# A change to a kernel

A Trainium2 kernel in raw Bass. Each change is traced through the code before it is run; then its result is given, and at the end why.

## The inputs

From the reference program:

~~~python
kernel_name = 'mk_audio_tower_d2_tok_audfeat768_r4_dc8526'
~~~

The reference program's inputs, by name, type and shape:

~~~text
x: float32 [16, 750, 192]
L0_tok_gamma: float32 [192]
L0_tok_beta: float32 [192]
L0_tok_w: float32 [192]
L0_tok_b: float32 [1]
L0_attn_log_lambda: float32 [192, 16]
L0_attn_Wd: float32 [192, 192]
L0_attn_bd: float32 [192]
L0_attn_WB: float32 [16, 192]
L0_attn_WC: float32 [16, 192]
L0_attn_Wout: float32 [192, 3072]
L0_attn_bout: float32 [192]
L0_ffn_gate_w: float32 [192, 16]
L0_ffn_gate_b: float32 [16]
L0_ffn_bias: float32 [16]
L0_ffn_Wu: float32 [16, 192, 128]
L0_ffn_bu: float32 [16, 128]
L0_ffn_Wg: float32 [16, 192, 128]
L0_ffn_bg: float32 [16, 128]
L0_ffn_Wd: float32 [16, 128, 192]
L0_ffn_bd: float32 [16, 192]
L0_ffn_sWu: float32 [192, 128]
L0_ffn_sbu: float32 [128]
L0_ffn_sWg: float32 [192, 128]
L0_ffn_sbg: float32 [128]
L0_ffn_sWd: float32 [128, 192]
L0_ffn_sbd: float32 [192]
L1_attn_w_qkv: float32 [576, 192]
L1_attn_b_qkv: float32 [576]
L1_attn_w_proj: float32 [192, 192]
L1_attn_b_proj: float32 [192]
L1_ffn_ln_w: float32 [192]
L1_ffn_w_router: float32 [192, 16]
L1_ffn_wi: float32 [16, 192, 768]
L1_ffn_wo: float32 [16, 768, 192]
~~~

## The kernel

This version passes the check below. Parts that the changes do not touch are left out, as marked.

~~~python
from contextlib import ExitStack
import concourse.bass as bass
from concourse import mybir
F32 = mybir.dt.float32
BF16 = mybir.dt.bfloat16
F32R = mybir.dt.float32r
I32 = mybir.dt.int32
U32 = mybir.dt.uint32
ALU = mybir.AluOpType
ACT = mybir.ActivationFunctionType
AX = mybir.AxisListType.X
NB, N_IN, D = 16, 750, 192
S = 525
T = NB * S
TP, TT = 105, 5
DS = D + 2
OFF = 512 - (S + 1) // 2
CUT = ((0, 512 - OFF), (512 - OFF, S))
KC, KT = 96, 2
def semaphores(nc, ctx, prefix):
    mine = []
    def sem(name):
        mine.append(nc.alloc_semaphore(prefix + name))
        return mine[-1]
# ... lines 25 to 30 left out
    def __init__(self, eng, sem, per=0, turn=0):
        self.eng, self.sem, self.base, self.n, self.per = eng, sem, turn * per, 0, per
# ... lines 33 to 39 left out
    def wait(self, back=0):
# ... lines 41 to 52 left out
NS, NU, NA = 16, 24, 128
NH = D - NA
def scan_constants(nc, ctx):
    sb = lambda name, shape, dt=F32: ctx.enter_context(nc.sbuf_tensor("ab_" + name, shape, dt))
    return {
        "ident": sb("ident", [128, 128]), "wdT": sb("wdT", [KC, KT, 256]), "wbcT": sb("wbcT", [KC, KT, 128]),
        "woutT": sb("woutT", [128, NU, D]), "nlam": sb("nlam", [128, NU]), "bdc": sb("bdc", [128, 2]),
        "bo": sb("bo", [TP, D]), "sel": sb("sel", [96, NU, 128], BF16),
    }
def token_selection(nc, x, gamma, beta, w, b0, score_d, h0, loglam, wd, bd, wb, wc, wout, bout, W):
    P, G = 125, N_IN // 125
    NP, RP, RS = NB // 2, 4, 2
    PER_S, PER_R = 3 + RSQRT_STEPS + 4, 3
    with ExitStack() as ctx:
        sb = lambda name, shape, dt=F32: ctx.enter_context(nc.sbuf_tensor("a_" + name, shape, dt))
        sem = semaphores(nc, ctx, "a_")
        xt = sb("xt", [P, 2 * RP, G, DS])
        prod = sb("prod", [P, 2, G * D])
        gam, bet, wr, bb = sb("gam", [P, D]), sb("bet", [P, D]), sb("wr", [P, D]), sb("bb", [P, 1])
# ... lines 72 to 80 left out
        both, over, place, base = sb("both", [P, G]), sb("over", [P, G]), sb("place", [P, G]), sb("base", [P, 1])
# ... lines 82 to 93 left out
        wd_n, wout_n = sb("wd_n", [KC, 2, D]), sb("wout_n", [KC, 2, D * NS])
        wb_n, wc_n = sb("wb_n", [NS, D]), sb("wc_n", [NS, D])
        w_hi = sb("w_hi", [KC, 2, NS // 2, 128])
        ll, la = sb("ll", [128, NU]), sb("la", [128, NU])
        pW = ctx.enter_context(nc.psum_tensor("a_pW", [128, 2, 512], F32))
        s_w, s_id0, s_id, s_wT, s_wTc, s_lam = (sem(n) for n in ("s_w", "s_id0", "s_id", "s_wT", "s_wTc", "s_lam"))
        NW = 1 + 2 + NU
        block = ctx.enter_context(nc.Block())
        @block.sync
        def _(sp):
            def weights():
# ... lines 105 to 108 left out
                sp.dma_start(ll[:, 0:NS], loglam[0:NA, :]).then_inc(s_w, 16)
                two = loglam[NA:D, :].rearrange("e (j t) -> t e j", t=2)
                for t in range(2):
                    sp.dma_start(ll[64 * t:64 * t + 64, NS:NU], two[t], allow_slow_non_contiguous=True).then_inc(s_w, 16)
                    sp.dma_start(W["bdc"][64 * t:64 * t + 64, 1:2], bd[NA:D].rearrange("(e a) -> e a", a=1)).then_inc(s_w, 16)
                sp.dma_start(W["bdc"][:, 0:1], bd[0:NA].rearrange("(e a) -> e a", a=1)).then_inc(s_w, 16)
                sp.dma_start(W["bo"][:, :], bout.rearrange("(a d) -> a d", a=1).broadcast_to([TP, D])).then_inc(s_w, 16)
# ... lines 116 to 123 left out
            for dst, src in ((gam, gamma), (bet, beta), (wr, w)):
                sp.dma_start(dst[:, :], src.rearrange("(a d) -> a d", a=1).broadcast_to([P, D])).then_inc(s_const, 16)
            sp.dma_start(bb[:, :], b0.rearrange("(a d) -> a d", a=1).broadcast_to([P, 1])).then_inc(s_const, 16)
            for m in range(1, RP - 1):
                rows(m)
            for m in range(NP):
# ... lines 130 to 136 left out
                sp.dma_start(srow[:, mine, :].rearrange("p q n -> p (q n)"),
                             score_d[2 * m:2 * m + 2].rearrange("(a q) n -> a (q n)", a=1).broadcast_to([P, 2 * N_IN]))\
# ... lines 139 to 141 left out
                elif m + RP - 2 < NP:
                    rows(m + RP - 2)
        @block.scalar
        def _(act):
# ... lines 146 to 159 left out
            def turned(n):
                act.wait_ge(s_wT, n + 1)
                if n == 0:
                    act.activation(W["wdT"][:, :, 0:D], pW[0:KC, 0, 0:2 * D].rearrange("p (c d) -> p c d", c=KT), ACT.Copy)
                    ins = act.activation(W["wdT"][:, :, D:256],
                                         pW[0:KC, 0, 0:2 * D].rearrange("p (c d) -> p c d", c=KT)[:, :, NA:D], ACT.Copy)
                elif n < 3:
                    c = n - 1
                    for g in range(3):
                        act.activation(W["wbcT"][:, c, 32 * g:32 * g + NS], pW[0:KC, n % 2, 0:NS], ACT.Copy)
                    ins = act.activation(W["wbcT"][:, c, 96:96 + NS], pW[0:KC, n % 2, NS:2 * NS], ACT.Copy)
                else:
                    ins = act.activation(W["woutT"][:, n - 3, :], pW[:, n % 2, 0:D], ACT.Copy)
# ... lines 173 to 194 left out
        def _(pool):
# ... lines 196 to 199 left out
            ident, sel = W["ident"], W["sel"]
            pool.memset(ident[:, :], 0.0).then_inc(s_id0, 1)
            pool.memset(sel[:, :, :], 0.0).then_inc(s_id0, 1)
            pool.memset(W["wbcT"][:, :, :], 0.0).then_inc(s_id0, 1)
# ... lines 204 to 206 left out
            for g in range(3):
                pool.wait_ge(s_id, 1 + 2 * g)
                m = sel[32 * g:32 * g + 32, 0:NS, :]
                pool.affine_select(out=m, in_=m, compare_op=ALU.not_equal, fill=1.0, base=0,
                                   pattern=[[-1, NS], [0, 128]], channel_multiplier=1).then_inc(s_id, 1)
                pool.wait_ge(s_id, 2 + 2 * g)
                m = sel[32 * g:32 * g + 32, NS:NU, :].rearrange("p j (t e) -> p j t e", t=2)
                pool.affine_select(out=m, in_=m, compare_op=ALU.not_equal, fill=1.0, base=0,
                                   pattern=[[-2, NS // 2], [-1, 2], [0, NH]], channel_multiplier=1).then_inc(s_id, 1)
            pool.wait_ge(s_w, 16 * 11)
            for r in range(2):
                pool.wait_ge(s_id, 7 + r)
                pool.tensor_copy(w_hi[:, r, :, :].rearrange("p j (t e) -> p (j t) e", t=2),
                                 wout_n[:, r, :].rearrange("p (d n) -> p n d", n=NS)[:, :, NA:D]).then_inc(s_id, 1)
            last_row = pool.to_reg(T - 1)
            for b in range(NB):
                slot = b % (2 * RP)
                pool.wait_ge(s_dest, b + 1)
                for g in range(G):
                    pool.indirect_dma_start(h0, bass.IndirectOffsetOnAxis(ap=dest[:, slot, g:g + 1], axis=0),
# ... lines 227 to 231 left out
        def _(pe):
            pe.wait_ge(s_id, 9)
            pe.wait_ge(s_w, 16 * 11)
            ident = W["ident"]
            w4 = wout_n[:, :, :].rearrange("p c (d n) -> p c n d", n=NS)
            for n in range(NW):
# ... lines 238 to 245 left out
                elif n < 3:
                    c = n - 1
                    pe.transpose(bank[0:KC, 0:NS], wb_n[:, c * KC:(c + 1) * KC], ident[0:NS, 0:NS])
                    ins = pe.transpose(bank[0:KC, NS:2 * NS], wc_n[:, c * KC:(c + 1) * KC], ident[0:NS, 0:NS])
                else:
                    u = n - 3
                    for r in range(2):
                        rows = w4[:, r, u, 0:NA] if u < NS else w_hi[:, r, u - NS, :]
# ... lines 254 to 256 left out
        def _(dve):
# ... lines 258 to 264 left out
            pre.after(v.tensor_tensor(cst[:, :], cst[:, :], bb[:, :], ALU.add))
            pre.after(v.memset(base[:, :], 0.5 * N_IN))
            def scores(m):
# ... lines 268 to 274 left out
                v.tensor_tensor(prod[:, :, :].rearrange("p q (g d) -> p (q g) d", g=G), x3,
                                gw[:, :].rearrange("p (a d) -> p a d", a=1).broadcast_to([P, 2 * G, D]), ALU.mult)\
# ... lines 277 to 330 left out
            v.scalar_tensor_tensor(W["nlam"][:, :], ll[:, :], -1.0, la[:, :], ALU.mult, ALU.subtract)
def at(turn, per, n):
    return turn * per + (CREDIT + n)
# ... lines 334 to 349 left out
def ssm(nc, h0, W, ct_d, h1, load_later):
    H0W, H1W = 263, S - 263
    HALF = [(0, H0W), (H0W, S)]
    RING = 4
    LAG = 2
    FS = 9
    GU, NG = 4, NU // 4
    FRONT_AT = {2 * s + 1: s for s in range(FS)}
    ACT_LAG, DVE_LAG = 4, 3
# ... lines 359 to 364 stand in the diff
        ps = lambda name, shape: ctx.enter_context(nc.psum_tensor("b_" + name, shape, F32))
        sem = semaphores(nc, ctx, "b_")
        ident, wdT, wbcT, woutT = W["ident"], W["wdT"], W["wbcT"], W["woutT"]
        nlam, bdc, bo, sel = W["nlam"], W["bdc"], W["bo"], W["sel"]
        h = sb("h", [TP, 2, TT, DS])
        hb = sb("hb", [TP, 2, TT, D])
        ho = sb("ho", [TP, 2, TT, D])
        xn = sb("xn", [TP, TT, D])
        xT = sb("xT", [KC, KT, S])
        za, zr, zl = sb("za", [128, 2, H0W]), sb("zr", [128, 2, H0W]), sb("zl", [128, 2, H0W])
        delta = sb("delta", [128, 2, 2, S])
        bs = sb("bs", [96, 2, S], BF16)
# ... lines 377 to 382 stand in the diff
        pA = ps("pA", [TP, 3, 512])
# ... lines 384 to 389 stand in the diff
        s = {n: sem("q_" + n) for n in names}
        s_aa = sem("s_aa")
        block = ctx.enter_context(nc.Block())
        v, a = nc.vector, nc.scalar
        def batches(eng, body):
            for k in range(2):
                body(k, 0, k, k == 0, False)
# ... lines 397 to 402 left out
        def _(sp):
            rows = lambda x, b: x[bass.ds(b * S, S), :].rearrange("(t p) d -> p t d", p=TP)
            for k in range(2):
                sp.dma_start(h[:, k, :, :], rows(h0, k)).then_inc(s_h[k], 16)
            def body(b, i, k, first, last, load):
                sp.wait_ge(s_ct[k], i * 32 + 32)
                for g in range(NG):
                    if not load and g in LATER_AT[k]:
                        load_later(sp, LATER_AT[k][g])
# ... lines 412 to 426 stand in the diff
                        sp.wait_ge(s["xn"], at(b, 1, 1))
                        sp.wait_ge(s["hb"], at(b, 1, 1))
                        sp.dma_start(h[:, k, :, :], rows(h0, b + 2)).then_inc(s_h[k], 16)
            def store(b, k):
                sp.wait_ge(s["fin"], at(b, 3, 3))
                sp.dma_start(rows(h1, b), ho[:, k, :, :]).then_inc(s_out[k], 16)
            for k in range(2):
# ... lines 434 to 442 left out
        def cb_count(g):
            return sum(16 if q * GU < NS else 32 for q in range(g % 3, g + 1, 3))
        CB_ALL = [cb_count(3 + q) for q in range(3)]
        @block.gpsimd
        def _(pool):
            for n in ("ys", "hb", "delta", "fin"):
                pool.sem_inc(s[n], CREDIT)
            def biased(b, i, k, c):
# ... lines 451 to 454 left out
                ins = pool.tensor_tensor(hb[:, k, 2 * c:2 * c + n, :], h[:, k, 2 * c:2 * c + n, 0:D],
                                         bo[:, :].rearrange("p (a d) -> p a d", a=1).broadcast_to([TP, n, D]), ALU.add)
                if c == 2:
                    ins.then_inc(s["hb"], 1)
            def step_width(b, k, step):
                q, half = (step - 3) // 2, (step - 3) % 2
                lo, hi = HALF[half]
                pool.wait_ge(s["ln"], at(b, 4, step - 2))
                pool.tensor_tensor(delta[:, k, q, lo:hi], zr[:, half, 0:hi - lo], zl[:, half, 0:hi - lo], ALU.add)\
                    .then_inc(s["delta"], 1)
# ... lines 465 to 470 left out
            def body(b, i, k, first, last):
                for u in range(NU):
                    g = u // GU
                    if u % GU == 0:
                        pool.wait_ge(s_cb[g % 3], b * CB_ALL[g % 3] + cb_count(g))
                    pool.wait_ge(s["hs"], at(b, NU, u + 1))
                    pool.wait_ge(s["wo"], at(b, NU, u + 1 - RING))
                    pool.tensor_tensor(ys[:, u % RING, :], hs[:, u % RING, :], cb[:, g % 3, u % GU, :],
# ... lines 479 to 481 left out
                    if not last and 3 <= FRONT_AT.get(u - DVE_LAG, FS) < 7:
# ... lines 483 to 492 left out
        def front_act(b, i, k, step, ln_ready=None):
            n = b * 1
            a_eng = nc.scalar
            a_eng.wait_ge(s["front"], at(b, FS, step + 1))
            if step < 3:
                if step == 1:
                    dst = xT[:, :, 4 * TP:S]
                    src = pF[0:KC, 0:2 * TP].rearrange("p (c l) -> p c l", c=2)
                else:
                    dst, src = xT[:, step // 2, 0:4 * TP], pF[0:KC, 0:4 * TP]
                a_eng.activation(dst, src, ACT.Copy).then_inc(s["faR"], 1)
            elif step < 7:
                q, half = (step - 3) // 2, (step - 3) % 2
                w = HALF[half][1] - HALF[half][0]
                if step == 3:
                    a_eng.wait_ge(s["delta"], at(b, 4, 0))
                else:
                    a_eng.wait_ge(s["delta"], at(b, 4, step - 4))
                a_eng.activation(za[:, half, 0:w], pF[:, 0:w], ACT.Abs, bias=bdc[:, q:q + 1]).then_inc(s_aa, 1)
                a_eng.activation(zr[:, half, 0:w], pF[:, 0:w], ACT.Relu, bias=bdc[:, q:q + 1]).then_inc(s["faR"], 1)
                base = b * 8 + 2 * (step - 3)
                a_eng.wait_ge(s_aa, base + 1)
                a_eng.activation(za[:, half, 0:w], za[:, half, 0:w], ACT.Exp, scale=-1.0).then_inc(s_aa, 1)
                a_eng.wait_ge(s_aa, base + 2)
                a_eng.activation(zl[:, half, 0:w], za[:, half, 0:w], ACT.Ln, bias=1.0).then_inc(s["ln"], 1)
            else:
# ... lines 519 to 529 stand in the diff
                half = step - 7
                lo, hi = HALF[half]
                a_eng = nc.scalar
                a_eng.wait_ge(s["bR"], at(b, 2, half + 1))
# ... lines 534 to 540 stand in the diff
            for t in range(TT):
                ins = nc.scalar.activation(xn[:, t, :], h[:, k, t, 0:D], ACT.Identity, bias=h[:, k, t, D + 1:D + 2],
                                           scale=h[:, k, t, D:D + 1])
            ins.then_inc(s["xn"], 1)
        def out_act(b, i, k):
            a_eng = nc.scalar
            a_eng.wait_ge(s["wo"], at(b, NU, NU))
            a_eng.wait_ge(s_out[k], i * 16)
            for c in range(3):
                n = 2 if c < 2 else 1
                a_eng.activation(ho[:, k, 2 * c:2 * c + n, :], pA[:, c, 0:n * D].rearrange("p (t d) -> p t d", t=n),
                                 ACT.Copy).then_inc(s["ev"], 1)
        @block.scalar
        def _(act):
            for n in ("faR", "b1", "b2", "ln", "ae", "xn", "ev"):
# ... lines 556 to 558 left out
            for step in range(FS):
                front_act(0, 0, 0, step)
                front_act_late(0, 0, 0, step)
            def body(b, i, k, first, last):
                for u in range(NU):
                    q = 0 if u < NS else 1
                    if u == 0:
                        act.wait_ge(s["delta"], at(b, 4, 4))
                    act.wait_ge(s["hs"], at(b, NU, u + 1 - RING))
                    act.activation(ae[:, u % RING, :], delta[:, k, q, :], ACT.Exp, scale=nlam[:, u:u + 1])\
                        .then_inc(s["ae"], 1)
# ... lines 570 to 581 left out
        def front_pe(b, i, k, step):
# ... lines 583 to 585 left out
            pe.wait_ge(s["faR"], at(b, FS, step))
            if step < 3:
# ... lines 588 to 591 left out
                for c, t, col in tiles:
                    ins = pe.transpose(pF[0:KC, col:col + TP], xn[:, t, c * KC:(c + 1) * KC], ident[0:TP, 0:TP])
            else:
                if step == 8:
                    pe.wait_ge(s["bR"], at(b, 2, 1))
                half = (step - 3) % 2
                lo, hi = HALF[half]
                for c in range(KT):
                    lhs = wdT[:, c, 128 * ((step - 3) // 2):][:, 0:128] if step < 7 else wbcT[:, c, :]
                    ins = pe.matmul(pF[:, 0:hi - lo], lhs, xT[:, c, lo:hi], start=(c == 0), stop=(c == KT - 1))
            ins.then_inc(s["front"], 1)
        @block.tensor
        def _(pe):
            for n in ("front", "B", "wo"):
                pe.sem_inc(s[n], CREDIT)
            for step in range(FS):
                front_pe(0, 0, 0, step)
# ... lines 609 to 615 stand in the diff
            def project(b, u):
                pe.wait_ge(s["ys"], at(b, NU, u + 1))
                for t in range(TT):
                    if u == 0 and t % 2 == 0:
                        pe.wait_ge(s["ev"], at(b, 3, t // 2 - 2))
                    into = pA[:, t // 2, (t % 2) * D:(t % 2 + 1) * D]
                    ins = pe.matmul(into, ys[:, u % RING, t * TP:(t + 1) * TP], woutT[:, u % NU, :],
                                    start=(u == 0 and t % 2 == 0), stop=(u % NU == NU - 1), skip_group_check=True)
                ins.then_inc(s["wo"], 1)
            for u in range(2):
# ... lines 626 to 634 stand in the diff
                    if u in FRONT_AT and not last:
                        front_pe(b + 1, i + k, 1 - k, FRONT_AT[u])
            batches(pe, body)
            for u in range(NU - LAG, NU):
                project(NB - 1, u)
        def front_dve(b, i, k, step):
            dve = nc.vector
            if step >= 7:
                half = step - 7
                lo, hi = HALF[half]
                dve.wait_ge(s["b1"], at(b, 2, half + 1))
                v.tensor_tensor(br[:, 0:hi - lo], pF[0:96, 0:hi - lo], bs[:, k, lo:hi], ALU.subtract)\
                    .then_inc(s["bR"], 1)
        def front_dve_late(b, i, k, step):
            dve = nc.vector
            if step >= 7:
                half = step - 7
                lo, hi = HALF[half]
                dve.wait_ge(s["b2"], at(b, 2, half + 1))
                v.tensor_tensor(bs[64:96, k, lo:hi], br[64:96, 0:hi - lo], b2[64:96, 0:hi - lo],
                                ALU.subtract)\
                    .then_inc(s["bs"], 1)
                dve.wait_ge(s["bs"], at(b, 2, half + 1))
        @block.vector
        def _(dve):
            for n in ("bR", "bs", "bm", "hs"):
                dve.sem_inc(s[n], CREDIT)
# ... lines 662 to 680 stand in the diff
                            front_dve_late(b + 1, i + k, 1 - k, FRONT_AT[u - DVE_LAG - 1])
                        if FRONT_AT.get(u - 2, 0) >= 7:
                            front_dve(b + 1, i + k, 1 - k, FRONT_AT[u - 2])
            batches(dve, body)
def dense_loads(nc, keep, wu, wg, swu, swg):
    E, HID, KA, KB = 16, 128, 128, D - 128
    EA = E + 1
    spare = keep.enter_context(nc.sbuf_tensor("cw_spare", [128, 13 * 4 * TP + EA * D], F32))
    raw = [spare[:, n * EA * HID:(n + 1) * EA * HID].rearrange("p (e n) -> p e n", e=EA) for n in range(4)]
    sem = semaphores(nc, keep, "cw_")
    s_raw = [sem(f"s_raw{n}") for n in range(5)]
    early = {"spare": spare, "raw": raw, "s_raw": s_raw}
    def load(sp, part):
# ... lines 694 to 700 left out
    early["load"] = load
    return early
def dense_experts(nc, early, keep, h1, gate_w, gate_b, bias, wu, bu, wg, bg, wd, bd, swu, sbu, swg, sbg, swd, sbd, wt_d, h2,
# ... lines 704 to 715 left out
    FS = 5
# ... lines 717 to 722 left out
    s_raw = early["s_raw"]
# ... lines 724 to 726 left out
    spare = early["spare"]
    wb = spare[:, 0:EA * N].rearrange("p (e n) -> p e n", e=EA)
    raws = [early["raw"][0], early["raw"][1], early["raw"][2], early["raw"][3],
            spare[:, GROUPS[3][0] * N:GROUPS[3][0] * N + EA * D].rearrange("p (e n) -> p e n", e=EA)]
    with keep, ExitStack() as ctx:
        sb = lambda name, shape, dt=F32: ctx.enter_context(nc.sbuf_tensor("c_" + name, shape, dt))
        ps = lambda name, shape: ctx.enter_context(nc.psum_tensor("c_" + name, shape, F32))
        sem = semaphores(nc, ctx, "c_")
# ... lines 735 to 761 left out
        pDQ, pF = ps("pD", [128, 3, 512]), ps("pF", [128, 512])
# ... lines 763 to 785 left out
        bank = lambda c, pair: (2 * c + pair) % 3
# ... lines 787 to 792 left out
        def _(sp):
            row = lambda x: x.rearrange("(a d) -> a d", a=1)
            for c in range(2):
                sp.dma_start(h[:, c, :, :], tiles(h1, c)).then_inc(s_h[c], 16)
# ... lines 797 to 800 left out
            sp.dma_start(gb_s[:, :], row(gate_b).broadcast_to([TP, E])).then_inc(s_w, 16)
            sp.dma_start(bi_s[:, :], row(bias).broadcast_to([TP, E])).then_inc(s_w, 16)
# ... lines 803 to 807 left out
            def weights(c, groups):
# ... lines 809 to 812 left out
                for g in groups:
                    lo, hi = GROUPS[g]
                    sp.wait_ge(s["ac"], at(c, EA, hi - EA))
                    src = wt_d[c, lo:hi, :].rearrange("(a e) n -> a (e n)", a=1)
                    sp.dma_start(wb[:, lo:hi, :].rearrange("p e n -> p (e n)"),
                                 src.broadcast_to([HID, (hi - lo) * N])).then_inc(s_wb[g], 16)
# ... lines 819 to 825 left out
            def body(c, i, k, last):
# ... lines 827 to 830 left out
                sp.dma_start(y[:, c % YR, :, :], tiles(h1, c)).then_inc(s_y[c % YR], 16)
# ... lines 832 to 836 left out
            def rows(c):
                if c < NC:
                    sp.wait_ge(s["xn1"], at(c - 2, 1, 1))
                    sp.dma_start(h[:, c % 2, :, :], tiles(h1, c)).then_inc(s_h[c % 2], 16)
            sp.dma_start(K["bv"][:, :], row(b_qkv[2 * D:3 * D]).broadcast_to([TP, D])).then_inc(s_bq, 16)
            sp.wait_ge(s_k0, 6)
            for j in range(4):
                src = b_qkv[0:2 * D].rearrange("(g j d) -> j d g", j=4, d=HD)[j]
                sp.dma_start(K["bqk"][HP * j:HP * j + HD, :], src, allow_slow_non_contiguous=True).then_inc(s_bq, 16)
# ... lines 846 to 917 left out
        def front_pe(c, i, k, step):
            pe = nc.tensor
            if step < 2:
# ... lines 921 to 925 left out
                for t in range(CT):
                    ins = pe.transpose(pF[:, t * TP:(t + 1) * TP], xn[:, t, step * KA:(step + 1) * KA],
                                       ident[0:TP, 0:TP])
            elif step == 2:
                pe.wait_ge(s["xT"], at(c, 2, 2))
                for t in range(CT):
                    for cc in range(KT):
                        ins = pe.matmul(pF[0:TP, t * E:(t + 1) * E], xT[:, k, cc, t * TP:(t + 1) * TP],
                                        gw_s[:, cc, :], start=(cc == 0), stop=(cc == KT - 1))
            elif step == 3:
                pe.wait_ge(s["w"], at(c, 1, 1))
                for t in range(CT):
                    ins = pe.transpose(pF[0:EA, t * TP:(t + 1) * TP], w[:, k, t, :], ident[0:TP, 0:TP])
# ... lines 939 to 947 left out
        def _(pe):
# ... lines 949 to 954 left out
            for step in range(2, FS - 1):
                front_pe(0, 0, 0, step)
            pe.wait_ge(s["wT"], at(0, 1, 1))
            for n in range(2):
                ins = pe.transpose(pF[:, n * EA:(n + 1) * EA], bn[:, n, :], ident[0:EA, 0:EA])
# ... lines 960 to 999 left out
            def body(c, i, k, last):
                for e in range(EA):
                    if e < EA - 1:
                        up_gate(c, k, e + 1)
                    elif last < 2:
                        up_gate(c + 1, 1 - k, 0)
                    if e == 1:
                        front_pe(c, i, k, FS - 1)
                    if e > 0:
                        down(c, k, e - 1)
                    elif c > 0:
# ... lines 1011 to 1016 left out
        def front_act(c, i, k, step):
            act = nc.scalar
            if step in (0, 1):
                act.wait_ge(s["front"], at(c, FS, step + 1))
                act.activation(xT[:, k, step, :], pF[:, 0:N], ACT.Copy).then_inc(s["xT"], 1)
            elif step == 3:
                act.wait_ge(s["front"], at(c, FS, 4))
                act.activation(wT[:, :], pF[0:EA, 0:N], ACT.Copy).then_inc(s["wT"], 1)
        def x_high(c, k):
# ... lines 1026 to 1028 left out
            act.activation(xp[HI][:, k, :, :], xT[:, k, :, :], ACT.Copy).then_inc(s["xh"], 1)
        def normalise(c, k, t):
            act = nc.scalar
            if t == 0:
                act.wait_ge(s["stat"], at(c, 1, 1))
                act.wait_ge(s["front"], at(c, FS, -3))
            ins = act.activation(xn[:, t, 0:D], h[:, k, t, :], ACT.Identity, bias=nb_[:, t:t + 1], scale=rs[:, t:t + 1])
            if t == CT - 1:
                ins.then_inc(s["xn1"], 1)
                act.wait_ge(s["xn1"], at(c, 1, 1))
                act.activation(xn[:, :, D:2 * KA], xn[:, :, KA:D], ACT.Copy).then_inc(s["xn"], 1)
# ... lines 1040 to 1054 left out
        def _(act):
            for n in ("xn1", "xn", "xT", "wT", "su", "exp", "xh", "hi", "zn"):
                act.sem_inc(s[n], CREDIT)
            def high_part(n):
                act.wait_ge(s_raw[n], 64 if n in (2, 3) else 32)
                act.activation(highs[n][:, :, :], raws[n][:, :, :], ACT.Copy).then_inc(s_hi, 1)
# ... lines 1061 to 1071 left out
            act.activation(bc[:, :, :], pF[:, 0:2 * EA].rearrange("p (n e) -> p n e", n=2), ACT.Copy)\
# ... lines 1073 to 1076 left out
            def body(c, i, k, last):
                for e in range(EA):
# ... lines 1079 to 1084 left out
                    act.activation(ap[HI][:, r, :], ac[:, r, :], ACT.Copy).then_inc(s["hi"], 1)
# ... lines 1086 to 1100 left out
        def statistics(c, i, k, part, st):
# ... lines 1102 to 1109 left out
            elif part == 1:
# ... lines 1111 to 1117 left out
            elif part == 2:
# ... lines 1119 to 1124 left out
        def result_statistics(c, part, st):
# ... lines 1126 to 1132 left out
            elif part == 1:
# ... lines 1134 to 1140 left out
            elif part == 2:
# ... lines 1142 to 1156 left out
        def ranks(st, x, n, steps=range(5)):
            shape = [TP, CT, n, n]
            mine = x.rearrange("p t (e a) -> p t e a", a=1).broadcast_to(shape)
            theirs = x.rearrange("p t (a f) -> p t a f", a=1).broadcast_to(shape)
            a, b = c1[:, :, 0:n, 0:n], c2[:, :, 0:n, 0:n]
            tr = tri[:, 0:n, 0:n].rearrange("p (a e) f -> p a e f", a=1).broadcast_to(shape)
            for step in steps:
                if step == 0:
                    st.after(v.tensor_tensor(a, theirs, mine, ALU.is_gt))
                elif step == 1:
                    st.after(v.tensor_tensor(b, theirs, mine, ALU.is_equal))
                elif step == 2:
                    st.after(v.tensor_tensor(b, b, tr, ALU.mult))
                elif step == 3:
# ... lines 1171 to 1173 left out
        def route(c, k, part, st):
            dve = nc.vector
            wide = lambda x, n=E: x[:, :].rearrange("p (t a) -> p t a", a=1).broadcast_to([TP, CT, n])
            flat = lambda x: x[:, :].rearrange("p (a e) -> p a e", a=1).broadcast_to([TP, CT, E])
            if part == 0:
                dve.wait_ge(s["front"], at(c, FS, 3))
                st.after(v.tensor_tensor(lg[:, :, :], pF[0:TP, 0:CT * E].rearrange("p (t e) -> p t e", t=CT),
# ... lines 1181 to 1183 left out
            elif part == 1:
# ... lines 1185 to 1191 left out
            elif part < 4:
                ranks(st, gs[:, :, :], G, range(2) if part == 2 else range(2, 5))
            elif part == 4:
                st.after(v.tensor_scalar(gm[:, :, :], rk[:, :, 0:G], 3.5, -3.0e38, ALU.is_gt, ALU.mult))
                pair = sm[:, :, :].rearrange("p t (g a) -> p t g a", a=2)
                st.after(v.tensor_tensor(pair, pair, gm[:, :, :].rearrange("p t (g a) -> p t g a", a=1)
                                         .broadcast_to([TP, CT, G, 2]), ALU.add))
            elif part < 10:
                ranks(st, sm[:, :, :], E, (part - 5,))
            else:
                st.after(v.tensor_scalar(rk[:, :, :], rk[:, :, :], 3.5, 2.5, ALU.is_lt, ALU.mult))
                dve.wait_ge(s["front"], at(c, FS, -FS - 1))
# ... lines 1204 to 1214 left out
        def _(dve):
# ... lines 1216 to 1272 left out
            def body(c, i, k, last):
                st = Steps(dve, s_ro, RP, c + 1)
                sv = Steps(dve, s_va, VP, c + 2)
                for e in range(EA):
                    if e < EA - 1:
                        hidden(c, k, e + 1)
                    elif last < 2:
# ... lines 1280 to 1310 left out
NHD, HD, HG = 12, 16, 3
# ... lines 1312 to 1315 left out
def attention_inputs(nc, xn_d, qk_d, vq_d, K):
    v = nc.vector
    with ExitStack() as both:
        xT = both.enter_context(nc.sbuf_tensor("ef_xT", [KC, NB, KT, S], BF16))
        vb = both.enter_context(nc.sbuf_tensor("ef_vb", [TP, NB, TT, D], F32))
        with ExitStack() as ctx:
            sb = lambda name, shape, dt=F32: ctx.enter_context(nc.sbuf_tensor("e_" + name, shape, dt))
            sem = semaphores(nc, ctx, "e_")
            ps = lambda name, shape, dt=F32: ctx.enter_context(nc.psum_tensor("e_" + name, shape, dt))
# ... lines 1325 to 1336 left out
            def _(sp):
                def load(b, i, k):
# ... lines 1339 to 1342 left out
                for k in range(2):
                    load(k, 0, k)
                def turn(b, i, k, last):
                    if b + 2 < NB:
                        load(b + 2, i + 1, k)
# ... lines 1348 to 1354 left out
            def _(pe):
# ... lines 1356 to 1366 left out
                def body(b, i, k, last):
                    pe.wait_ge(s["xT"], at(b, 1, 1))
                    for r in range(3):
# ... lines 1370 to 1372 left out
                        for lo, hi in CUT:
                            for c in range(KT):
                                ins = pe.matmul(pQ[:, r, OFF + lo:OFF + hi], K["wcT"][:, c, r * 128:(r + 1) * 128],
# ... lines 1376 to 1389 left out
            def _(act):
                for n in ("xT", "y"):
                    act.sem_inc(s[n], CREDIT)
                def columns(b, i, k):
                    act.wait_ge(s["tr"], at(b, 1, 1))
                    for c in range(KT):
                        ins = nc.scalar.activation(
                            xT[:, b, c, :].rearrange("p (t l) -> p t l", t=TT),
                            pT[:, c, 0:TT * (TP + 1)].rearrange("p (t l) -> p t l", t=TT)[:, :, 0:TP], ACT.Copy)
                    ins.then_inc(s["xT"], 1)
                columns(0, 0, 0)
                def body(b, i, k, last):
                    for r in range(3):
                        act.wait_ge(s["qk"], at(b, 3, r + 1))
                        act.wait_ge(s["max"], at(b, 3, r - 2))
                        nc.scalar.activation(y[:, r, :], pQ[:, r, OFF:OFF + S], ACT.Identity,
# ... lines 1406 to 1465 left out
                st0.after(v.scalar_tensor_tensor(K["cs"][:, :], K["sc"][:, 3:4], HD ** -0.5, K["sc"][:, 4:5],
                                                 ALU.mult, ALU.mult))
                st0.after(v.reciprocal(K["csi"][:, :], K["cs"][:, :]))
        with ExitStack() as ctx:
            sb = lambda name, shape, dt=F32: ctx.enter_context(nc.sbuf_tensor("f_" + name, shape, dt))
            sem = semaphores(nc, ctx, "f_")
            ps = lambda name, shape, dt=F32: ctx.enter_context(nc.psum_tensor("f_" + name, shape, dt))
# ... lines 1473 to 1545 left out
    sb = lambda name, shape, dt=F32: ctx.enter_context(nc.sbuf_tensor("k_" + name, shape, dt))
# ... lines 1547 to 1556 left out
QM, QR = 512, S - 512
NT = 17
ST = 20
def heads_apart(pool, sem, mask, n=1):
# ... lines 1561 to 1574 left out
def attention_heads(nc, scratch, K, O, wi_r, wo_r):
# ... lines 1576 to 1578 left out
    with ExitStack() as ctx:
        sb = lambda name, shape, dt=F32: ctx.enter_context(nc.sbuf_tensor("g_" + name, shape, dt))
        sem = semaphores(nc, ctx, "g_")
        RING, NQ = 4, HG * NT
# ... lines 1583 to 1600 left out
        def _(sp):
            def load(b, i, k):
# ... lines 1603 to 1649 left out
                    pool.tensor_tensor(stt[:, k, 0, c:c + 1], raw[:, k, c:c + 1], K["cs"][:, 0:1],
                                       ALU.mult).then_inc(s["mn"], 1)
# ... lines 1652 to 1657 left out
            pe.sem_inc(s["S"], CREDIT)
# ... lines 1659 to 1677 left out
        def _(act):
            act.sem_inc(s["exp"], CREDIT)
            act.wait_ge(s_i, 4)
            cs = act.alloc_register("g_cs")
# ... lines 1682 to 1720 left out
    with ExitStack() as ctx:
        sb = lambda name, shape, dt=F32: ctx.enter_context(nc.sbuf_tensor("h_" + name, shape, dt))
        sem = semaphores(nc, ctx, "h_")
        TN = HG * NT // 3
        W = 4 * 4 * QR + QR
# ... lines 1726 to 1825 left out
        def _(pe):
# ... lines 1827 to 1868 left out
            def rest(b, k, g, rows):
# ... lines 1870 to 1876 left out
                ins = pe.matmul(pR[:, 16 * QR:W], kt[:, k, g, :, :].rearrange("p j e -> p (j e)"), qk[:, k, g, QM:S],
# ... lines 1878 to 1895 left out
            def body(b, i, k, first, last):
                for n in range(TN):
                    if n + 1 < TN:
                        fill(b, i, k, n + 1)
                    elif last < 2:
# ... lines 1901 to 1903 left out
                    elif not first:
# ... lines 1905 to 1913 left out
        def _(act):
            for n in ("E", "Er"):
                act.sem_inc(s[n], CREDIT)
            cs = act.alloc_register("h_cs")
            act.reg_load(cs, K["cs"][0:1, 0:1].bitcast(I32))
# ... lines 1919 to 1921 left out
            def body(b, i, k, last):
                for n in range(TN):
                    act.wait_ge(s["S"], at(b, TN, n + 1))
                    act.wait_ge(s["P"], at(b, TN, n + 1 - EXR))
                    nc.scalar.activation(ex[:, (b * TN + n) % EXR, :], pS[:, (n + k) % 2, :, :].rearrange("p t l -> p (t l)"),
                                         ACT.Exp, scale=cs).then_inc(s["E"], 1)
                    if n - 1 in REST:
# ... lines 1929 to 1931 left out
                        nc.scalar.activation(exr[:, :], pR[:, 0:W], ACT.Exp, scale=cs).then_inc(s["Er"], 1)
# ... lines 1933 to 2019 left out
    sb = lambda name, shape, dt=F32: keep.enter_context(nc.sbuf_tensor("m_" + name, shape, dt))
    return sb("ident", [128, 128]), sb("wi_r", [128, 2, 768]), sb("wo_r", [128, 6, D]), sb("chunk", [1, 2, NCH], I32)
NCH, CROWS = 48, 256
def switch_experts(nc, O, O_held, keep, ident, wi_r, wo_r, chunk, K, b_proj, h2, ln_w, w_router, wi, wo, slots, out):
    E, F, CAP = 16, 768, 64
    FT = F // 128
    NT = NB * TT
# ... lines 2027 to 2040 left out
    with O_held, ExitStack() as ctx:
        sb = lambda name, shape, dt=F32: ctx.enter_context(nc.sbuf_tensor("n_" + name, shape, dt))
        ps = lambda name, shape: ctx.enter_context(nc.psum_tensor("n_" + name, shape, F32))
        sem = semaphores(nc, ctx, "n_")
# ... lines 2045 to 2078 left out
        def _(sp):
            wide = lambda x: x.rearrange("(a d) -> a d", a=1).broadcast_to([TP, D])
# ... lines 2081 to 2097 left out
        def _(pool):
# ... lines 2099 to 2103 left out
            def biased(m):
                pool.wait_ge(s_h[m % R], m // R * 16 + 16)
                x = base[:, m % R, :, :]
                pool.tensor_tensor(x, x, bp[:, :].rearrange("p (a d) -> p a d", a=1).broadcast_to([TP, TW, D]),
# ... lines 2108 to 2194 left out
        def _(act):
# ... lines 2196 to 2210 left out
            def bases(m):
                r = m % 2
                act.wait_ge(s_tok, 7)
                nc.scalar.activation(nx[:, r, :, SW - 1].bitcast(I32), tok[:, m * TW:(m + 1) * TW], ACT.Copy)
# ... lines 2215 to 2218 left out
            def copies(m, q):
                act.wait_ge(s["T"], at(m, 2, q + 1))
                act.wait_ge(s["L"], at(m, 1, 0))
                for lo in range(0, 2 * TT, 4):
                    w_ = min(4, 2 * TT - lo)
                    ins = nc.scalar.activation(xT[:, q * 2 * TT + lo:q * 2 * TT + lo + w_, :],
                                               pT[:, lo // 4, 0:w_ * TP].rearrange("p (n l) -> p n l", n=w_), ACT.Copy)
# ... lines 2226 to 2245 left out
        def _(dve):
            for n in ("oq", "y", "stat", "nrm", "lg", "oh", "dest", "prob", "ou"):
                dve.sem_inc(s[n], CREDIT)
            wide = lambda x: x[:, :].rearrange("p (t a) -> p t a", a=1).broadcast_to([TP, TW, E])
# ... lines 2250 to 2288 left out
            def normed(m):
                dve.wait_ge(s["xs"], at(m, 1, 1))
                x = nx[:, m % 2, :, 0:D]
                v.tensor_tensor(x, x, lnw[:, :].rearrange("p (a d) -> p a d", a=1).broadcast_to([TP, TW, D]), ALU.mult)\
                    .then_inc(s["nrm"], 1)
            def choice(m, st):
# ... lines 2295 to 2298 left out
                st.after(v.tensor_tensor(eq[:, :, :], eq[:, :, :], desc[:, :].rearrange("p (a e) -> p a e", a=1)
                                         .broadcast_to([TP, TW, E]), ALU.mult))
# ... lines 2301 to 2305 left out
            def destinations(m, st):
# ... lines 2307 to 2309 left out
                ahead = carry[:, k, :, :].rearrange("p q (a e) -> p q a e", a=1).broadcast_to([TP, 2, TT, E])
# ... lines 2311 to 2337 left out
            def chunk_list():
# ... lines 2339 to 2348 left out
                st.after(v.tensor_tensor(four, total.rearrange("p (e a) -> p e a", a=1).broadcast_to([1, E, 4]),
                                         least[:, :].rearrange("p (a n) -> p a n", a=1).broadcast_to([1, E, 4]), ALU.is_gt))
                st.after(v.tensor_reduce(need, four, AX, ALU.add))
                st.after(v.tensor_tensor_scan(upto, one, need, 0.0, ALU.mult, ALU.add))
                across = lambda x: x.rearrange("p (a e) -> p a e", a=1).broadcast_to([1, NCH, E])
                st.after(v.tensor_tensor(left, across(upto),
                                         step.rearrange("p (i a) -> p i a", a=1).broadcast_to([1, NCH, E]), ALU.is_le))
# ... lines 2356 to 2382 left out
    with ExitStack() as ctx:
        sb = lambda name, shape, dt=F32: ctx.enter_context(nc.sbuf_tensor("o_" + name, shape, dt))
        ps = lambda name, shape: ctx.enter_context(nc.psum_tensor("o_" + name, shape, F32))
        sem = semaphores(nc, ctx, "o_")
# ... lines 2387 to 2492 left out
        def _(act):
            act.sem_inc(s["xh"], CREDIT)
            act.sem_inc(s["hh"], CREDIT)
            def columns(c):
                act.wait_ge(s["T"], at(c, 1, 1))
                act.wait_ge(s["H"], at(c, 3, -3))
                nc.scalar.activation(xT[HI][:, c % 2, :, :], pT[:, :, :], ACT.Copy).then_inc(s["xh"], 1)
# ... lines 2500 to 2505 left out
            def high_in(c):
# ... lines 2507 to 2509 left out
                nc.scalar.activation(wi_s[HI][:, c % WR, :], raw_i[c % 2][:, 0, :], ACT.Copy).then_inc(s_ih, 1)
                nc.scalar.activation(wi_t[:, c % WR, :], raw_i[c % 2][:, 1, :], ACT.Copy).then_inc(s_ih, 1)
            def high_out(c):
# ... lines 2513 to 2515 left out
                nc.scalar.activation(wo_s[:, c % WR, :, HI, :], raw_o[c % 2][:, :, :], ACT.Copy).then_inc(s_oh, 1)
# ... lines 2517 to 2604 left out
def trunk(nc, x, tok_gamma, tok_beta, tok_w, tok_b, ssm_lam, ssm_wd, ssm_bd, ssm_wb, ssm_wc, ssm_wout, ssm_bout,
          gate_w, gate_b, gate_bias, wu, bu, wg, bg, wd, bd, swu, sbu, swg, sbg, swd, sbd,
          w_qkv, b_qkv, w_proj, b_proj, ln_w, w_router, wi, wo, out):
    dram = lambda name, shape, dt=F32: nc.dram_tensor("dram_" + name, shape, dt, kind="Internal").ap()
    h0 = dram("h0", (T, DS))
    h1, h2 = (dram(f"h{n}", (T, D)) for n in range(1, 3))
    scratch = {
        "xn": dram("xn", (NB * TT, TP, D)),
        "qk": dram("qk", (NB, 128, 6 * S), BF16),
        "vq": dram("vq", (NB, S, NHD * HP), BF16), "st": dram("st", (NB, 128, 2 * HG * ST)),
        "slots": dram("slots", (16 * NB * 64 + 512, SW)),
    }
    with ExitStack() as lasting:
        K = attention_constants(nc, lasting)
        dense_held = ExitStack()
        early = dense_loads(nc, dense_held, wu, wg, swu, swg)
        with ExitStack() as held:
# ... lines 2622 to 2628 stand in the diff
        with ExitStack() as keep:
            ident, wi_r, wo_r, chunk = first_weights(nc, keep)
            O_held = ExitStack()
            O = O_held.enter_context(nc.sbuf_tensor("hn_o", [128, NB, HG, S], F32))
            attention_heads(nc, scratch, K, O, wi_r, wo_r)
            switch_experts(nc, O, O_held, keep, ident, wi_r, wo_r, chunk, K, b_proj, h2, ln_w, w_router, wi, wo,
                           scratch["slots"], out)
_INS = ['x', 'L0_tok_gamma', 'L0_tok_beta', 'L0_tok_w', 'L0_tok_b',
# ... lines 2637 to 2642 left out
def kernel(**inputs):
# ... lines 2644 to 2649 left out
    for name in _INS:
        a = _np.ascontiguousarray(inputs[name])
# ... lines 2652 to 2659 left out
~~~

## The check

Each version is built for the chip and then run in the instruction-level simulator with its race detector on. The run must end, and the outputs must be finite and agree with the reference within bounds. A version can fail by a data race, a semaphore race, a deadlock, NaN or inf, wrong values, a read of memory that it has not written, or a refusal by the build. The simulator fills memory that was never written with NaN and refuses most reads of bytes that still belong to an earlier tile. The race detector takes semaphore waits and drains, with what follows from them, as order. Queue order serves between TensorE's matmuls and transposes, except in the row-tile case below; on another engine it does not order a compute instruction's write after an earlier compute instruction's read, whatever the distance. It also counts as data races, when nothing orders them, two engines on one PSUM bank and 32-partition quadrant, reads included; two matmuls from different row tiles of one tiling mode into one bank and quadrant; and two Pool instructions in which different Q7 cores both read or both write the same 16 partitions, the cores being counted from each operand's start partition. A wait on an engine's compute instruction covers its earlier compute instructions. Most reads of SBUF or PSUM bytes last written under another tensor's name are refused, padding included.

## Change 1, to the kernel above

~~~diff
--- before.py
+++ after.py
@@ -359,6 +359,8 @@
     HB_AT = {14: 0, 17: 1, 20: 2}
     SUM_AT = {3: 0, 5: 1, 7: 2}
     OUT_AT = 4
+    INPUT_AT = {1: 0, 2: 1}
+    B0, C0 = 64, 32
     LATER_AT = ({2: 0}, {0: 1})
     with ExitStack() as ctx:
         sb = lambda name, shape, dt=F32: ctx.enter_context(nc.sbuf_tensor("b_" + name, shape, dt))
@@ -377,6 +379,7 @@
         br, b2 = sb("br", [96, H0W]), sb("b2", [96, H0W], BF16)
         cs = sb("cs", [128, 2, S])
         cb = sb("cb", [128, 3, GU, S])
+        bb = sb("bb", [128, (NU - NS) // GU, GU, S])
         ae, hs, ys = (sb(n, [128, RING, S]) for n in ("ae", "hs", "ys"))
         pB = ps("pB", [128, 2, 1024])
         pF = ps("pF", [128, 512])
@@ -384,6 +387,7 @@
         s_h = [sem(f"s_h{k}") for k in range(2)]
         s_cb = [sem(f"s_cb{k}") for k in range(3)]
         s_ct = [sem(f"s_ct{k}") for k in range(2)]
+        s_bb = [sem(f"s_bb{q}") for q in range((NU - NS) // GU)]
         s_out = [sem(f"s_out{k}") for k in range(2)]
         names = ("xn", "front", "faR", "b1", "bR", "b2", "bs", "ln", "delta", "B", "bm", "ae", "hs", "ys",
                  "wo", "ev", "fin", "hb")
@@ -412,15 +416,22 @@
                     n_dma = 16 if g * GU < NS else 32
                     sp.wait_ge(s["ys"], at(b, NU, (g - 2) * GU))
                     if g * GU < NS:
-                        src = ct_d[b, g * GU:(g + 1) * GU, :].rearrange("(a n) l -> a (n l)", a=1)
+                        src = ct_d[b, C0 + g * GU:C0 + (g + 1) * GU, :].rearrange("(a n) l -> a (n l)", a=1)
                         sp.dma_start(cb[:, g % 3, :, :].rearrange("p n l -> p (n l)"),
                                      src.broadcast_to([128, GU * S])).then_inc(s_cb[g % 3], 16)
                     else:
                         j = g * GU - NS
                         for t in range(2):
-                            src = ct_d[b, 2 * j:2 * j + 2 * GU, :].rearrange("(n t) l -> t n l", t=2)
+                            src = ct_d[b, C0 + 2 * j:C0 + 2 * j + 2 * GU, :].rearrange("(n t) l -> t n l", t=2)
                             sp.dma_start(cb[64 * t:64 * t + 64, g % 3, :, :],
                                          src[t:t + 1].broadcast_to([64, GU, S])).then_inc(s_cb[g % 3], 16)
+                    if g in INPUT_AT:
+                        q = INPUT_AT[g]
+                        sp.wait_ge(s["hs"], at(b, NU, NS + (q + 1) * GU - NU))
+                        for t in range(2):
+                            src = ct_d[b, 2 * q * GU:2 * (q + 1) * GU, :].rearrange("(n t) l -> t n l", t=2)
+                            sp.dma_start(bb[64 * t:64 * t + 64, q, :, :],
+                                         src[t:t + 1].broadcast_to([64, GU, S])).then_inc(s_bb[q], 16)
                     if g == 3 and not first:
                         store(b - 1, 1 - k)
                     if g == NG - 1 and load:
@@ -519,11 +530,11 @@
                 half = step - 7
                 lo, hi = HALF[half]
                 if half == 0:
-                    a_eng.wait_ge(s["B"], at(b, NU, -NU))
+                    a_eng.wait_ge(s["B"], at(b, NS, -NS))
                 a_eng.activation(bs[:, k, lo:hi], pF[0:96, 0:hi - lo], ACT.Copy).then_inc(s["b1"], 1)
                 if half == 0:
                     a_eng.wait_ge(s_ct[k], i * 32)
-                a_eng.activation(cs[96:96 + NS, k, lo:hi], pF[96:96 + NS, 0:hi - lo], ACT.Copy)\
+                a_eng.activation(cs[B0:B0 + C0 + NS, k, lo:hi], pF[B0:B0 + C0 + NS, 0:hi - lo], ACT.Copy)\
                     .then_inc(s["faR"], 1)
         def front_act_late(b, i, k, step):
             if step >= 7:
@@ -534,7 +545,7 @@
                 a_eng.activation(bs[32:64, k, lo:hi], br[32:64, 0:hi - lo], ACT.Copy)
                 a_eng.activation(b2[64:96, 0:hi - lo], br[64:96, 0:hi - lo], ACT.Copy).then_inc(s["b2"], 1)
                 a_eng.wait_ge(s["faR"], at(b, FS, step + 1))
-                a_eng.dma_start(ct_d[b, :, lo:hi], cs[96:96 + NS, k, lo:hi]).then_inc(s_ct[k], 16)
+                a_eng.dma_start(ct_d[b, :, lo:hi], cs[B0:B0 + C0 + NS, k, lo:hi]).then_inc(s_ct[k], 16)
         def front_ln_act(b, i, k):
             nc.scalar.wait_ge(s_h[k], i * 16 + 16)
             nc.scalar.wait_ge(s["front"], at(b, FS, 0))
@@ -609,7 +620,7 @@
             def spread(b, k, u):
                 if u == 0:
                     pe.wait_ge(s["bs"], at(b, 2, 2))
-                pe.wait_ge(s["hs"], at(b, NU, u + 1 - 2))
+                pe.wait_ge(s["hs"], at(b, NU, u - 1 if u > 1 else NS - 1 + u - NU))
                 for lo, hi in CUT:
                     ins = pe.matmul(pB[:, u % 2, OFF + lo:OFF + hi], sel[:, u, :], bs[:, k, lo:hi], start=True, stop=True)
                 ins.then_inc(s["B"], 1)
@@ -626,9 +637,9 @@
                 spread(0, 0, u)
             def body(b, i, k, first, last):
                 for u in range(NU):
-                    if u < NU - 2:
+                    if u < NS - 2:
                         spread(b, k, u + 2)
-                    elif not last:
+                    elif u >= NU - 2 and not last:
                         spread(b + 1, 1 - k, u + 2 - NU)
                     if u >= LAG or not first:
                         project(b, u - LAG)
@@ -662,19 +673,24 @@
             for step in range(FS):
                 front_dve(0, 0, 0, step)
                 front_dve_late(0, 0, 0, step)
+            def inputs(u):
+                return pB[:, u % 2, OFF:OFF + S] if u < NS else bb[:, (u - NS) // GU, (u - NS) % GU, :]
             def weigh(b, k, u):
                 if u == 0:
                     dve.wait_ge(s["delta"], at(b, 4, 4))
-                dve.wait_ge(s["B"], at(b, NU, u + 1))
-                v.tensor_tensor(pB[:, u % 2, OFF:OFF + S], delta[:, k, 0 if u < NS else 1, :], pB[:, u % 2, OFF:OFF + S],
-                                ALU.mult).then_inc(s["bm"], 1)
+                if u < NS:
+                    dve.wait_ge(s["B"], at(b, NS, u + 1))
+                elif (u - NS) % GU == 0:
+                    dve.wait_ge(s_bb[(u - NS) // GU], b * 32 + 32)
+                x = inputs(u)
+                v.tensor_tensor(x, delta[:, k, 0 if u < NS else 1, :], x, ALU.mult).then_inc(s["bm"], 1)
             def body(b, i, k, first, last):
                 for u in range(NU):
                     weigh(b, k, u)
                     dve.wait_ge(s["ae"], at(b, NU, u + 1))
                     dve.wait_ge(s["bm"], at(b, NU, u + 1))
                     dve.wait_ge(s["ys"], at(b, NU, u + 1 - RING))
-                    v.tensor_tensor_scan(hs[:, u % RING, :], ae[:, u % RING, :], pB[:, u % 2, OFF:OFF + S], 0.0,
+                    v.tensor_tensor_scan(hs[:, u % RING, :], ae[:, u % RING, :], inputs(u), 0.0,
                                          ALU.mult, ALU.add).then_inc(s["hs"], 1)
                     if not last:
                         if u - DVE_LAG - 1 in FRONT_AT:
@@ -2622,7 +2638,7 @@
             W = scan_constants(nc, held)
             token_selection(nc, x, tok_gamma, tok_beta, tok_w, tok_b, dram("score", (NB, N_IN)), h0,
                             ssm_lam, ssm_wd, ssm_bd, ssm_wb, ssm_wc, ssm_wout, ssm_bout, W)
-            ssm(nc, h0, W, dram("ct", (NB, 16, S)), h1, early["load"])
+            ssm(nc, h0, W, dram("ct", (NB, 48, S)), h1, early["load"])
         dense_experts(nc, early, dense_held, h1, gate_w, gate_b, gate_bias, wu, bu, wg, bg, wd, bd, swu, sbu, swg, sbg, swd, sbd,
                       dram("wt", (T // (4 * TP), 17, 4 * TP)), h2, w_qkv, b_qkv, w_proj, scratch["xn"], K)
         attention_inputs(nc, scratch["xn"], scratch["qk"], scratch["vq"], K)
~~~

### Trace

1. Hunks in order.
   - Constants `INPUT_AT = {1: 0, 2: 1}`, `B0, C0 = 64, 32`.
   - New SBUF tensor `bb` `[128, 2, 4, 525]` F32.
   - New semaphores `s_bb[0..1]`.
   - SP body: `cb` sources shifted by `C0` rows of `ct_d`; new loads of `bb` at g = 1 and g = 2, behind a wait on `hs`.
   - `front_act`: the wait on `B` uses NS instead of NU; the `cs` copy covers partitions 64 to 111 of `pF` instead of 96 to 111.
   - `front_act_late`: the DMA to `ct_d` takes those 48 partitions.
   - `spread`: new `hs` wait. PE body: spreads only for u < 16.
   - DVE: `inputs(u)` is `pB` for u < 16 and `bb` after; `weigh` waits on `B` or `s_bb`.
   - `ct` grows to 48 rows.

2. Space. `bb` takes 8 * 525 * 4 = 16800 bytes per partition. The printed `b_` tensors come to about 120950 bytes with it, the `ab_` constants to about 29060 and `cw_spare` to 8724 * 4 = 34896, about 184900 together. The Trainium skill's SBUF page gives about 208 KiB usable, 212992 bytes. About 28000 bytes stay for the `k_` constants, whose lines are left out, so the total cannot be formed. Nothing printed shows an overflow.

3. Contents of `ct_d`. Is every new row defined, and the right one? `wbcT` is cleared by memset, then columns 32g to 32g+15 get the B weights for g = 0, 1, 2 and columns 96 to 111 the C weights. The matmul with `lhs = wbcT[:, c, :]` writes all 128 partitions of `pF`. So `pF[64:80]` is B, `pF[80:96]` is zero and `pF[96:112]` is C. Rows 0 to 15 of `ct_d[b]` are B and rows 32 to 47 are C, matching `C0 + g * GU`. For q = 0 the source rows are 0 to 7, t = 0 takes rows 0, 2, 4, 6; for q = 1 rows 8 to 15. Unit u = 16 + 4q + n then holds state 2(4q + n) + t on partition half t. The `sel` pattern `[[-2, NS // 2], [-1, 2], [0, NH]]` picks the same state 2j + t. The values agree.

4. `bb` loads. Each q gets two DMAs of 16 per batch, so the wait `b * 32 + 32` is the full count. The overwrite in batch b waits for `hs` at b*24 + 16 + 4(q+1) - 24: for q = 0 that is 20 scans of batch b-1, for q = 1 all 24. At b = 1, q = 0 this means units 16 to 19 of batch 0 have been scanned, and each scan follows its `weigh` through `bm`. At b = 0 the thresholds are `CREDIT` - 4 and `CREDIT`, met by `dve.sem_inc`. The next increments of one `s_bb` cannot start before the current wait has been met. SP at g = 1 first waits for `ys` at b*24 - 4, which already needs those scans, so the `hs` wait adds no cycle. At g = 2 the same holds with b*24.

5. `spread` counts. For u = 2 the wait is b*24 + 1, the scan of u = 0; for u = 15 it is b*24 + 14, the scan of u = 13. For u = 0 of a next batch it is b*24 - 9, meaning 15 scans of the previous batch: unit 14, the last user of slot 0. For u = 1 it is -8, unit 15. The body issues u + 2 = 2 to 15 for u = 0 to 13 and units 0 and 1 of the next batch at u = 22, 23: 16 increments of `B` per batch. `weigh` waits at(b, 16, u + 1), which matches. `at(b, NS, -NS)` is all 16 spreads of batch b-2, the last readers of `bs[:, k]`. These close.

6. DVE on `bb`: `weigh` and the scan each have two SBUF inputs starting at partition 0, F32, which is legal. The scan waits on `bm`, which still counts all 24 units. This closes too.

7. The widened `cs` copy. Its lines:
   `a_eng.activation(bs[:, k, lo:hi], pF[0:96, 0:hi - lo], ACT.Copy).then_inc(s["b1"], 1)`
   then `a_eng.activation(cs[B0:B0 + C0 + NS, k, lo:hi], pF[B0:B0 + C0 + NS, 0:hi - lo], ACT.Copy)` with an increment of `faR`.
   The operand is 48 partitions from 64, in `pF`, which is `[128, 512]` F32 and so one bank. It touches quadrant 2 (64 to 95) and quadrant 3 (96 to 127). The old copy touched quadrant 3 only.
   Does another engine access quadrant 2 of that bank in this interval? `front_dve` runs `v.tensor_tensor(br[:, 0:hi - lo], pF[0:96, 0:hi - lo], bs[:, k, lo:hi], ALU.subtract)`, which reads quadrants 0, 1 and 2. Its only wait there is `dve.wait_ge(s["b1"], at(b, 2, half + 1))`.

8. Is there an order between the two reads? `b1` is raised by the `bs` copy, the instruction before the `cs` copy on ScalarE, so it says nothing about the `cs` copy. DVE does not wait for the matching `faR`. In the other direction, ScalarE waits on `bR` only in `front_act_late`, after the `cs` copy is issued. Between the two ScalarE copies stands only, for half 0, the wait `s_ct[k]` >= i*32, which is 0 for batch 0 and passes.
   First trip, batch 0, step 7: ScalarE finishes `bs` for columns 0 to 262, `b1` becomes `CREDIT` + 1; DVE starts on `pF[0:96]` while ScalarE starts on `pF[64:112]`. Step 8 is the same, with no wait at all between the copies.
   The Trainium skill's PSUM page says that ScalarE and VectorE reading one bank and one 32-partition quadrant collide, reads against reads included, with wrong data. Before the change the two reads stood in different quadrants, which that page allows.

9. Remaining places: the `cs` overwrite waits on `s_ct` for the previous DMA of that slot, and the DMA waits on `faR` at step + 1. The three-way split in `bs` still serves units 0 to 15. No fault there.

10. Weighing. Steps 3 to 6 close, and the left-out `k_` constants leave a small doubt about space. The overlap of steps 7 and 8 is unordered on every schedule from the first batch's step 7, and the check counts two engines on one PSUM bank and quadrant as a data race. The forecast is a data race between ScalarE's `cs` copy and DVE's `br` subtraction on `pF`, partitions 64 to 95.

Verdict before the run: it fails with a data race (chance of passing: 4 in 100).

### Result

The version failed with a data race.

~~~text
PsumBankConflict: PSUM bank conflict (core 0): DVE READ(b_pF) and the earlier Activation READ(b_pF) both use PSUM bank 4, partitions 64-95, and nothing orders them: the earlier instruction is Activation instruction #256 and engine DVE is only synchronized with Activation instructions through #255.
Prior Instruction I-2970 : ACT Activation wait:S[b_s_ct0]>=0 out=[dt.float32@b_cs_set+67200:[[1050, 48], [1, 263]]] in=[dt.float32@b_pF_set+32768:[[512, 48], [1, 263]], 0, 1, 0] func=ActivationFunctionType.Copy  update:S[b_q_faR]++1
Current Instruction I-5481 : DVE TensorTensor wait:S[b_q_b1]>=65 out=[dt.float32@b_br_set:[[263, 96], [1, 263]]] in=[dt.float32@b_pF_set:[[512, 96], [1, 263]], dt.bfloat16@b_bs_set:[[1050, 96], [1, 263]]] op=AluOpType.subtract  update:S[b_q_bR]++1
~~~

## Trying a fix

Steps 7 and 8 found this fault. Activation #256 is the widened `cs` copy that raises `b_q_faR`; DVE waits only for `b_q_b1` >= 65, raised by #255, the `bs` copy. Both read `b_pF`, bank 4, partitions 64-95. DVE's subtraction must follow #256.

~~~diff
--- before.py
+++ after.py
@@ -655,4 +655,5 @@
                 lo, hi = HALF[half]
                 dve.wait_ge(s["b1"], at(b, 2, half + 1))
+                dve.wait_ge(s["faR"], at(b, FS, step + 1))
                 v.tensor_tensor(br[:, 0:hi - lo], pF[0:96, 0:hi - lo], bs[:, k, lo:hi], ALU.subtract)\
                     .then_inc(s["bR"], 1)
~~~

`faR` rises once in each of nine steps, so `at(b, FS, step + 1)` names the `cs` copy of the same half and orders both reads. ScalarE reaches its `bR` wait only after that copy, so no new cycle appears. PE's step 8 waits on `bR`, which keeps later copies behind. The remaining risks are the left-out ordering before the next batch's front and a second fault that the first hid; the counts of steps 4 and 5 close. Chance of passing: 90 in 100.

The patched version passed the check.

The pass confirms that waiting for the `cs` copy's `faR` orders the two reads and that no second fault in the check lay behind this one; the patched version was not run on a chip. The sentence that DVE's subtraction must follow #256 is stricter than the rule: either read may come first, as long as the two are ordered, and the patch chose this order. The patch cures the fault and keeps the whole change. It gives up the overlap of the `cs` copy with DVE's subtraction. The kept `b1` wait is redundant, since `faR` is raised after `b1` on the same engine.

## Why change 1 failed

The deciding rule is in the check and in the Trainium skill's PSUM page, which reports ScalarE-read with VectorE-read on one bank and quadrant as an error with mostly wrong reads. On hardware that error and wrong reads are to be expected when the two overlap (not run). Before the change the `cs` copy read `pF[96:96 + NS, 0:hi - lo]`, in quadrant 3, which the subtraction's `pF[0:96, 0:hi - lo]` never enters.

The trace in hindsight. Step 8, on the facts of step 7, decided it, and both hold. The space doubt left in step 2, resting on the left-out `k_` lines, is settled, since the version was built and ran into the race check. The counts in steps 4 and 5 recompute: `hs` thresholds of -4 and 0 around b*24, -9 and -8 for `spread`, 16 increments of `B` per batch. The patched version passed with them unchanged.

To carry over. When a PSUM read is widened to more partitions, list the 32-partition quadrants it newly enters and check that every other engine touching that bank there is ordered with this instruction itself, not only with the instruction before it; reads count too.
